# A change to a kernel

A Trainium2 kernel in raw Bass. Each change is traced through the code before it is run; then its result is given, and at the end why.

## The inputs

The reference program's inputs, by name, type and shape:

~~~text
x: float32 [4, 1024, 256]
ctx_1024: float32 [4, 77, 256]
mask_BxSxS2_bk1: bool [4, 1024, 77]
L0_attn_Wq: float32 [256, 256]
L0_attn_bq: float32 [256]
L0_attn_Wk: float32 [256, 256]
L0_attn_bk: float32 [256]
L0_attn_Wv: float32 [256, 256]
L0_attn_bv: float32 [256]
L0_attn_Wo: float32 [256, 256]
L0_attn_bo: float32 [256]
L0_attn_W_cross: float32 [16, 16, 16]
L0_attn_shift_weights: float32 [16, 8]
L0_attn_gate: float32 [16]
L0_xattn_Wq: float32 [256, 256]
L0_xattn_Wk: float32 [256, 256]
L0_xattn_Wv: float32 [256, 256]
L0_xattn_Wo: float32 [256, 256]
L0_ffn_w_gate: int32 [768, 256]
L0_ffn_w_up: int32 [768, 256]
L0_ffn_w_down: int32 [256, 768]
~~~

## The kernel

This version passes the check below. Parts that the changes do not touch are left out, as marked.

~~~python
from contextlib import ExitStack
import concourse.bass as bass
from concourse import mybir
F32 = mybir.dt.float32
F32R = mybir.dt.float32r
BF16 = mybir.dt.bfloat16
I32 = mybir.dt.int32
U8 = mybir.dt.uint8
ALU = mybir.AluOpType
ACT = mybir.ActivationFunctionType
AX = mybir.AxisListType.X
P = 128
NEG = -1.0e30
EPS = 1e-5
HG = 4
# ... lines 16 to 21 left out
def program(nc, x, ctx_t, mask_t, Wq, bq, Wk_t, bk, Wv_t, bv, Wo_t, bo, W_cross, shift_w, gate,
            xWq, xWk, xWv, xWo, gate_t, up_t, down_t, out):
    B, S, D = x.shape
    S2 = ctx_t.shape[2]
    H, HD = W_cross.shape[0], W_cross.shape[1]
    MS = shift_w.shape[1]
# ... lines 28 to 31 left out
    J = CH // P
    G = B * H // HG
    GB = H // HG
    HP = P // HD
# ... lines 36 to 39 left out
    VW = 2 * HD
    VC = HD + 1
    NKT = S // P
    NB = 3
    SCALE = float(HD) ** -0.5
    WSCALE = 1.0 / 127.0
    NCH = B * S // CH
    DT = S * H // P
    assert (D, HD, S, S2 <= SK, HG * VW, NCH) == (256, 16, 1024, True, P, 2 * B)
    def dram(name, shape, dt):
        return nc.dram_tensor(name, shape, dt, kind="Internal").ap()
    qk3 = dram("qk3", (2, B, KT, 3, P, S), BF16)
    vs = dram("vs", (G, P, NKT, VC * HG), F32)
    rd3 = dram("rd3", (B, 3, H, S), BF16)
    xq3 = dram("xq3", (B, KT, 3, P, S), BF16)
    xk3 = dram("xk3", (KT, 3, P, B * SK), BF16)
    xrd3 = dram("xrd3", (B, 3, H, S), BF16)
    xv = x.rearrange("b (h j p) d -> (b h) p j d", j=J, p=P)
    ov = out.rearrange("b (h j p) d -> (b h) p j d", j=J, p=P)
    root = ExitStack()
    with root:
        side = ["left"]
        def sb(scope, name, shape, dt=F32):
            return scope.enter_context(nc.sbuf_tensor(name, shape, dt, side=side[0]))
        def sem(name):
            return root.enter_context(nc.semaphore(name))
        def sems(name, n):
            return [sem(f"{name}{i}") for i in range(n)]
        bank = [root.enter_context(nc.psum_tensor(f"bank{i}", [P, 512], F32)) for i in range(8)]
        s_phase = sem("s_phase")
        def arrive(eng):
            eng.drain().then_inc(s_phase, 1)
        def barrier(eng, n):
            arrive(eng)
            eng.wait_ge(s_phase, 5 * n)
# ... lines 75 to 81 stand in the diff
        ones = sb(root, "ones", [P, 512], BF16)
        minus = sb(root, "minus", [2, 512], BF16)
        xres = sb(root, "xres", [P, NCH, J, D])
        wo = sb(root, "wo", [P, KT, D])
        xwq = sb(root, "xwq", [P, KT, D])
        xwo = sb(root, "xwo", [P, KT, D])
        bo_b = sb(root, "bo_b", [P, D])
        vx = sb(root, "vx", [SK, B, H, VC])
        NSUM = J + 7
        def moments(v, s_sum, c, src, stat, mom, ve, sign=1.0):
            for j in range(J):
                nc.vector.bn_stats(stat[:, j], src[:, j]).then_inc(s_sum, 1)
            v.wait_ge(s_sum, NSUM * c + J)
            even, odd = stat[:, :, 1], stat[:, :, 4]
            nc.vector.tensor_tensor(mom[:, 1], even, odd, ALU.add).then_inc(s_sum, 1)
            nc.vector.tensor_tensor(mom[:, 2], even, odd, ALU.subtract).then_inc(s_sum, 1)
            nc.vector.tensor_tensor(mom[:, 3], stat[:, :, 2], stat[:, :, 5], ALU.add).then_inc(s_sum, 1)
            v.wait_ge(s_sum, NSUM * c + J + 3)
            nc.vector.tensor_scalar(mom[:, 0], mom[:, 1], 0.5 * sign, None, ALU.mult).then_inc(s_sum, 1)
            nc.vector.scalar_tensor_tensor(mom[:, 4], mom[:, 2], 0.25, mom[:, 2], ALU.mult, ALU.mult).then_inc(s_sum, 1)
            nc.vector.tensor_scalar(mom[:, 5], mom[:, 3], 1.0 / D, EPS, ALU.mult, ALU.add).then_inc(s_sum, 1)
            v.wait_ge(s_sum, NSUM * c + J + 6)
            nc.vector.tensor_tensor(ve, mom[:, 4], mom[:, 5], ALU.add).then_inc(s_sum, 1)
        def cut_products(dst, terms):
            n = 0
            for a, b in terms:
                for i, j in ((0, 0), (0, 1), (1, 0)):
                    mm = nc.tensor.matmul(dst, a[:, i], b[:, j], start=(n == 0), stop=(n == 3 * len(terms) - 1))
                    n += 1
            return mm
        s_xb = sem("s_xb")
        qkv = root.enter_context(ExitStack())
        wq = sb(qkv, "wq", [P, 2, KT, D], F32R)
        wk = sb(qkv, "wk", [P, 2, KT, D], F32R)
        wv = sb(qkv, "wv", [P, 2, KT, D], F32R)
        qkb = sb(qkv, "qkb", [P, 2, KT])
        bv_b = sb(qkv, "bv_b", [P, D])
        n_q = sb(qkv, "n_q", [P, KT, D])
        n_k = sb(qkv, "n_k", [P, KT, D])
        n_v = sb(qkv, "n_v", [P, KT, D])
        bq_c = sb(qkv, "bq_c", [P, KT])
        wc = sb(qkv, "wc", [P, KT, HD])
        sw = sb(qkv, "sw", [P, KT, MS])
        gt = sb(qkv, "gt", [P, KT])
        ge = sb(qkv, "ge", [P, KT])
        gs = sb(qkv, "gs", [P, 2, KT])
        blk = sb(qkv, "blk", [P, P])
# ... lines 129 to 135 stand in the diff
        ve = sb(qkv, "a_ve", [P, 2, J])
        rstd = sb(qkv, "a_rstd", [P, 2, J])
        negm = sb(qkv, "a_negm", [P, 2, J])
        xn = sb(qkv, "a_xn", [P, 2, J, D])
        xnt = sb(qkv, "a_xnt", [P, 2, 2, KT, CH], F32R)
        parts = sb(qkv, "a_parts", [P, 2, 4, 3, CH], BF16)
        rest = sb(qkv, "a_rest", [P, 4, CH])
        vst = sb(qkv, "a_vst", [P, 2, GB, J, VC, HG])
        xwk = sb(qkv, "xwk", [P, KT, D])
        xwv = sb(qkv, "xwv", [P, KT, D])
        ctx = sb(qkv, "ctx", [P, KT, B * S2])
        kp = sb(qkv, "kp", [P, KT, 3, B, SK], BF16)
        kr = sb(qkv, "kr", [P, KT, B, S2])
        ldx = sems("a_ldx", NCH)
        s_gate = sem("a_gate")
        s_small = sem("a_small")
        s_nm = sem("a_nm")
        s_wq = sem("a_wq")
        s_wk = sem("a_wk")
        s_wv = sem("a_wv")
        s_ctx = sem("a_ctx")
        s_later = sem("a_later")
        s_g = sem("a_g")
        s_con = sem("a_con")
        s_a = sem("a_a")
        s_v = sem("a_v")
        s_ab = sem("a_ab")
# ... lines 163 to 191 left out
        def part_at(n, part):
            return 2 - part if n < KT else part
        def qkv_sync(sp):
            sp.dma_start(xres[:, 0], xv[0]).then_inc(ldx[0], 16)
# ... lines 196 to 212 left out
            for c in range(2, NCH):
                sp.dma_start(xres[:, c], xv[c]).then_inc(ldx[c], 16)
            for dst, src in ((wo, Wo_t), (xwq, xWq), (xwo, xWo)):
                sp.dma_start(dst[:], src.rearrange("(t p) n -> p t n", p=P)).then_inc(s_later, 16)
            sp.dma_start(bo_b[:], bo.rearrange("(a n) -> a n", a=1).to_broadcast([P, D])).then_inc(s_later, 16)
# ... lines 218 to 245 left out
        N_AHEAD = sum(AHEAD_AT.values())
        def ahead(c, w):
            at = sum(AHEAD_AT[k] for k in AHEAD_AT if k < (c, w))
# ... lines 249 to 255 left out
                self_vector(v, ahead(c, w))
        def qkv_gpsimd(g):
            nc.gpsimd.memset(blk[:], 1.0).then_inc(s_g, 1)
            nc.gpsimd.memset(tau[:], 0.0).then_inc(s_g, 1)
            nc.gpsimd.memset(ident[:], 0.0).then_inc(s_g, 1)
            nc.gpsimd.memset(mhalf[:], -0.5).then_inc(s_g, 1)
            nc.gpsimd.memset(ones[:], 1.0).then_inc(s_pad, 1)
            nc.gpsimd.memset(minus[:], -1.0).then_inc(s_pad, 1)
            g.wait_ge(s_g, 4)
            nc.gpsimd.affine_select(out=blk[:], in_=blk[:], compare_op=ALU.is_ge, fill=0.0,
                                    base=0, pattern=[[-HD, HP], [0, HD]], channel_multiplier=1).then_inc(s_g, 1)
            nc.gpsimd.affine_select(out=tau[:], in_=tau[:], compare_op=ALU.not_equal, fill=1.0,
                                    base=0, pattern=[[-1, MS], [1, P]], channel_multiplier=-1).then_inc(s_g, 1)
            nc.gpsimd.affine_select(out=ident[:], in_=ident[:], compare_op=ALU.not_equal, fill=1.0,
                                    base=0, pattern=[[-1, P]], channel_multiplier=1).then_inc(s_g, 1)
            g.wait_ge(s_g, 7)
            nc.gpsimd.affine_select(out=blk[:], in_=blk[:], compare_op=ALU.is_ge, fill=0.0,
                                    base=HD - 1, pattern=[[HD, HP], [0, HD]], channel_multiplier=-1).then_inc(s_g, 1)
            g.wait_ge(s_g, 8)
            def weight_low(raw, w, which):
                g.wait_ge(s_wh, which + 1)
                nc.gpsimd.tensor_tensor(w[:, 1], raw[:], w[:, 0].bitcast(F32), ALU.subtract).then_inc(s_kl, 1)
            nc.gpsimd.memset(kp[:], 0.0).then_inc(s_con, 1)
            power1(g, 0)
            nc.gpsimd.memset(vx[:], 0.0).then_inc(s_con, 1)
            g.wait_ge(s_con, 2)
            nc.gpsimd.memset(vx[0:S2, :, :, HD:VC], 1.0).then_inc(s_con, 1)
            weight_low(n_k, wk, 0)
            weight_low(n_v, wv, 1)
# ... lines 285 to 307 stand in the diff
                nc.gpsimd.tensor_tensor(parts[:, c % 2, n, part_at(n, 2)], rest[:, n], parts[:, c % 2, n, part_at(n, 1)],
                                        ALU.subtract).then_inc(s_lo, 1)
            for c in range(NCH):
                low(c, 0)
                low(c, 1)
                if c + 2 < NCH:
                    power1(g, c + 2)
                low(c, 2)
                low(c, 3)
            g.wait_ge(s_lo, 4 * NCH)
        def power1(g, c):
            g.wait_ge(s_sum, NSUM * (c + 1))
            need(g, s_xn, J * (c - 1))
            nc.gpsimd.tensor_tensor(rstd[:, c % 2], ve[:, c % 2], mhalf[:], ALU.pow).then_inc(s_pow, 1)
            g.wait_ge(s_pow, c + 1)
            nc.gpsimd.tensor_tensor(negm[:, c % 2], mom[:, c % 2, 0], rstd[:, c % 2], ALU.mult).then_inc(s_nm, 1)
        def qkv_vector(v):
            def stats1(c):
                v.wait_ge(ldx[c], 16)
                need(v, s_nm, c - 1)
                moments(v, s_sum, c, xres[:, c], stat[:, c % 2], mom[:, c % 2], ve[:, c % 2], -1.0)
            def turned_low(c):
                for k in range(KT):
                    v.wait_ge(s_xh, KT * c + k + 1)
                    nc.vector.tensor_tensor(xnt[:, c % 2, 1, k], bank[TB[k]][:], xnt[:, c % 2, 0, k].bitcast(F32),
                                            ALU.subtract).then_inc(s_xt, 1)
            def split(c, n):
# ... lines 335 to 337 left out
                nc.vector.scalar_tensor_tensor(rest[:, n], bank[QKB[n]][:], qkb[:, n // KT, n % KT:n % KT + 1],
                                               parts[:, u, n, part_at(n, 0)], ALU.add, ALU.subtract).then_inc(s_r, 1)
# ... lines 340 to 342 left out
            nc.vector.tensor_scalar(ge[:], ge[:], 1.0, None, ALU.add).then_inc(s_v, 1)
# ... lines 344 to 347 left out
            nc.vector.tensor_scalar(gs[:, 1, :], ge[:], -SCALE, SCALE, ALU.mult, ALU.add).then_inc(s_v, 1)
# ... lines 349 to 351 left out
            for s in range(MS):
                for t in range(KT):
                    if s == 0:
                        nc.vector.tensor_scalar(mix[:, t, :], tau[:, 0, :], sw[:, t, 0:1], None, ALU.mult).then_inc(s_v, 1)
                    else:
                        v.wait_ge(s_v, n - KT + 1)
                        nc.vector.scalar_tensor_tensor(mix[:, t, :], tau[:, s, :], sw[:, t, s:s + 1],
                                                       mix[:, t, :], ALU.mult, ALU.add).then_inc(s_v, 1)
# ... lines 360 to 364 left out
            for t in range(KT):
                v.wait_ge(s_v, n - KT + 1)
                nc.vector.scalar_tensor_tensor(
                    mix[:, t, :].rearrange("p (h g) -> p h g", h=HP),
                    wc[:, t:t + 1, :].to_broadcast([P, HP, HD]), gs[:, 0, t:t + 1],
                    mix[:, t, :].rearrange("p (h g) -> p h g", h=HP), ALU.mult, ALU.add).then_inc(s_v, 1)
# ... lines 371 to 390 left out
            for c in range(NCH):
# ... lines 392 to 401 left out
                for w in range(2):
# ... lines 403 to 405 left out
                    for i in range(2):
                        m = nc.vector.tensor_tensor(
                            vst[:, c % 2, :, 2 * w + i, 0:HD].rearrange("p g d h -> p g h d"),
                            bank[VB[w]][:, i * D:(i + 1) * D].rearrange("p (g h d) -> p g h d", g=GB, h=HG),
                            bv_b[:].rearrange("p (g h d) -> p g h d", g=GB, h=HG), ALU.add)
                    m.then_inc(s_ve, 1)
        def qkv_scalar(a):
# ... lines 413 to 417 left out
            a.dma_start(xres[:, 1], xv[1]).then_inc(ldx[1], 16)
            a.wait_ge(s_gate, 16 * KT)
            nc.scalar.activation(ge[:], gt[:], ACT.Exp, scale=-1.0).then_inc(s_a, 1)
            def normalise1(c):
# ... lines 422 to 424 left out
                for j in range(J):
                    nc.scalar.activation(xn[:, u, j], xres[:, c, j], ACT.Identity, scale=rstd[:, u, j:j + 1],
# ... lines 427 to 438 left out
            a.wait_ge(s_con, 3)
# ... lines 440 to 476 left out
        def qkv_tensor(t):
            def turn(c):
                t.wait_ge(s_xn, J * (c + 1))
                if c > NCH - 2:
                    t.wait_ge(s_mxe, ahead(c - 2, 1).stop)
# ... lines 482 to 542 left out
            t.wait_ge(s_xt, KT * NCH)
            t.wait_ge(s_r, 4 * (NCH - 1) + 1)
        def self_plan():
            mx_units, st_units, sets = [], [], []
            for half in range(2):
                for r in range(4):
                    if half:
                        mx_units += [(half, 1, r, h, 1, 0, 512, False) for h in range(HG)]
                    hb = HG // (r + 1)
                    mx_units += [(half, 2 * half, r, h, hb, half * 512, (r + 1) * P, True)
                                 for h in range(0, HG, hb)]
            for half in range(2):
                for kt in range(4 * half + 4):
                    diag = kt >= 4 * half
                    q0 = (kt % 4) * P if diag else 0
                    n = 512 - q0
                    hb = max(1, (512 // n) // 2 * 2)
                    first = len(st_units)
                    st_units += [(half, kt, h, hb, q0, n, diag) for h in range(0, HG, hb)]
                    sets.append((half, kt, first, len(st_units), kt == 0, kt == 4 * half + 3, q0, n, hb))
            return mx_units, st_units, sets
        mx_units, st_units, sets = self_plan()
        NST = len(st_units)
        n_half = sum(1 for m in mx_units if m[0] == 0)
        half_end = [max(s[3] for s in sets if s[0] == h) for h in range(2)]
        joint_end = [sets[s - s % 2 + 1][3] for s in range(len(sets))]
        ring = [("m", i) for i in range(len(mx_units))]
# ... lines 570 to 580 stand in the diff
            plan += [("p", s, -1) for s in range(len(sets)) if joint_end[s] - 1 == NST + u - LAG]
            plan += [("p", s, 0) for s in range(len(sets)) if joint_end[s] - 1 == u - LAG]
            if u == LATE:
                plan.append(("r", NMX - 1, 0))
            upto = max(0, u - LATE + 1) * (NMX - 1) // (NST - LATE)
            plan += [("r", n, 1) for n in range(at, upto)]
            at = upto
        side[0] = "right"
        stq, stk, va = [], [], []
        def place_self(scope, n):
            for i in range(len(stq), len(stq) + n):
                stq.append(sb(scope, f"stq{i}", [P, 2, HG, 512], BF16))
                stk.append(sb(scope, f"stk{i}", [P, HG, S], BF16))
                va.append(sb(scope, f"va{i}", [P, NKT, VC, HG]))
        self_right = root.enter_context(ExitStack())
        pm = sb(self_right, "pm", [P, 3, HG, 4])
        mxv = sb(self_right, "mxv", [P, HG * 4])
        mt = sb(self_right, "mt", [P, 2, 2, HG * 4], BF16)
        mrow = sb(self_right, "mrow", [2 * HG * 4, 2, 2, P], BF16)
        place_self(self_right, 2)
        side[0] = "left"
        ld = sems("b_ld", NB)
        NLD = 2 * len(Q_RUNS) + len(K_RUNS) + 1
        s_set = sems("b_set", NB)
        s_pad = sem("b_pad")
        s_mxf = sem("b_mxf")
        s_mxe = sem("b_mxe")
        s_cmb = sem("b_cmb")
        s_mt = sem("b_mt")
# ... lines 610 to 615 stand in the diff
        NOUT = 16 * (HG + 1)
        def load_self(eng, g):
            b, i, n = g // GB, g % GB, g % NB
            if g < NB:
                eng.wait_ge(s_pad, 2)
                eng.dma_start(stk[n][R:RM].rearrange("p h s -> p (h s)").rearrange("p (n s) -> p n s", s=512),
                              minus[:, None, :].to_broadcast([2, HG * S // 512, 512])).then_inc(s_set[n], 16)
            heads = slice(HG * (i % 2), HG * (i % 2 + 1))
            for slot, first, number in Q_RUNS:
                for c in range(2):
                    eng.dma_start(stq[n][HD * slot:HD * (slot + number), c],
                                  qk3[0, b, i // 2, first:first + number, :, c * 512:(c + 1) * 512]
                                  .rearrange("c (r h) s -> (c r) h s", h=HP)[:, heads]).then_inc(ld[n], 16)
            for slot, first, number in K_RUNS:
                eng.dma_start(stk[n][HD * slot:HD * (slot + number)],
                              qk3[1, b, i // 2, first:first + number]
                              .rearrange("c (r h) s -> (c r) h s", h=HP)[:, heads]).then_inc(ld[n], 16)
            eng.dma_start(va[n][:].rearrange("p n d h -> p n (d h)"), vs[g]).then_inc(ld[n], 16)
        def self_sync(sp):
            def maxima(g, c):
                sp.wait_ge(s_mxe, g * NMX + ring.index(("t", c)) + 1)
                sp.dma_start(stq[g % NB][R:RM, c].rearrange("a h q -> a (h q)"),
                             mrow[:, g % 2, c]).then_inc(md[g % 2][c], 16)
            def store(g):
                b, i = g // GB, g % GB
                sp.wait_ge(s_u, 2 * g + 2)
                for h in range(HG):
                    row = HD * (HG * (i % 2) + h)
                    sp.dma_start(oall[row:row + HD, b, i // 2],
                                 u_out[h * VW:h * VW + HD, g % 2]).then_inc(us[g % 2], 16)
                rows = S // DT * HG
                sp.dma_start(den[rows * i:rows * (i + 1), b],
                             u_out[HD:P:VW, g % 2].rearrange("a (c t) -> a c t", t=DT)).then_inc(us[g % 2], 16)
            maxima(0, 0)
            for g in range(G):
                maxima(g, 1)
                if g:
                    store(g - 1)
                    if g + NB - 1 < G:
                        sp.wait_ge(s_pv, g * NST)
                        load_self(sp, g + NB - 1)
                if g + 1 < G:
                    maxima(g + 1, 0)
                b = g // GB - 1
                if b >= 0 and g % GB == 2:
                    store_shares(sp, b)
                if b >= 0 and g % GB == 3:
                    load_shares(sp, b)
# ... lines 664 to 673 stand in the diff
            def item(g, n):
                kind, m = ring[n]
                N = g * NMX + n
                src = bank[mx_bank(N)]
                v.wait_ge(s_mxf, N + 1)
                if kind == "t":
                    nc.vector.tensor_copy(mrow[:, g % 2, m], src[0:32, 0:P // 2].bitcast(BF16)).then_inc(s_mxe, 1)
                    return
                half, k, r, h0, hb, _, w, _ = mx_units[m]
                nc.vector.tensor_reduce(pm[:, k, h0:h0 + hb, r],
                                        src[:, 0:hb * w].rearrange("p (h w) -> p h w", h=hb),
                                        AX, ALU.max).then_inc(s_mxe, 1)
                if m == n_half - 1 or m == len(mx_units) - 1:
                    parts_of_max(g, half, N)
            def parts_of_max(g, c, N):
                v.wait_ge(s_mxe, N + 1)
                m = pm[:, c].rearrange("p h r -> p (h r)")
                if c:
                    nc.vector.tensor_tensor(mxv[:], m, pm[:, 2].rearrange("p h r -> p (h r)"), ALU.max).then_inc(s_cmb, 1)
                    v.wait_ge(s_cmb, 3 * g + 2)
                    m = mxv[:]
                nc.vector.tensor_copy(mt[:, c, 0], m).then_inc(s_cmb, 1)
                v.wait_ge(s_cmb, 3 * g + (3 if c else 1))
                nc.vector.tensor_tensor(mt[:, c, 1], m, mt[:, c, 0], ALU.subtract).then_inc(s_mt, 1)
            if some:
                for n in some:
                    item(0, n)
                return
            for g in range(G):
                item(g, NMX - 1)
                if g + 1 < G:
                    for n in range(NMX - 1):
                        item(g + 1, n)
                b = g // GB - 1
                if b >= 0 and g % GB == 1:
                    shares(v, b)
            mid_early_vector(v)
        def self_scalar(a):
            def outputs(g, c):
                if c == 0:
                    need(a, us[g % 2], NOUT * (g // 2))
                a.wait_ge(s_pv, g * NST + half_end[c])
# ... lines 716 to 719 left out
            for g in range(G):
                for u, (half, kt, h0, hb, q0, n, diag) in enumerate(st_units):
                    U = g * NST + u
                    a.wait_ge(s_st, U + 1)
                    need(a, s_pv, U + 1 - NPS)
                    nc.scalar.activation(prob[:, U % NPS, 0:hb * n], bank[STB[U % NSB]][:, 0:hb * n],
                                         ACT.Exp).then_inc(s_ex, 1)
                    if u == half_end[0] + LAG + 2:
                        outputs(g, 0)
                    if g and u == LAG + 2:
                        outputs(g - 1, 1)
            outputs(G - 1, 1)
        def self_tensor(t, some):
            def maxima(g, n):
                i, N = g % NB, g * NMX + n
                kind, m = ring[n]
                dst = bank[mx_bank(N)]
                if n == 0:
                    t.wait_ge(ld[i], 16 * NLD * (g // NB + 1))
                need(t, s_mxe, N if N == N_AHEAD else N - 1 if N < N_AHEAD + 2 else N + 1 - NMB)
                if kind == "t":
                    t.wait_ge(s_mt, 2 * g + m + 1)
                    nc.tensor.transpose(dst[0:32, 0:P // 2].bitcast(BF16),
                                        mt[:, m].rearrange("p t m -> p (t m)"), identb[:]).then_inc(s_mxf, 1)
                    return
                half, k, r, h0, hb, k0, w, diag = mx_units[m]
                for h in range(hb):
                    mm = nc.tensor.matmul(dst[:, h * w:(h + 1) * w],
                                          stq[i][0:R, half, h0 + h, r * P:(r + 1) * P],
                                          stk[i][0:R, h0 + h, k0:k0 + w],
                                          start=(h == 0), stop=not diag, skip_group_check=True)
                if diag:
                    mm = nc.tensor.matmul(dst[:, 0:hb * w].rearrange("p (h w) -> p h w", h=hb)[:, :, w - P:w],
                                          identb[:], tri_q[:, 0:hb], start=False, stop=True, skip_group_check=True)
                mm.then_inc(s_mxf, 1)
            def scores(g, u):
                i, U = g % NB, g * NST + u
                half, kt, h0, hb, q0, n, diag = st_units[u]
                if g < NB and u == 0:
                    t.wait_ge(s_set[g], 16)
                if u == 0 or u == half_end[0]:
                    t.wait_ge(md[g % 2][half], 16 * (g // 2 + 1))
                need(t, s_ex, U + 1 - NSB)
                dst = bank[STB[U % NSB]]
# ... lines 764 to 779 stand in the diff
                                          start=fresh, stop=last)
                mm.then_inc(s_pv, end - first)
            if some:
                for n in some:
                    maxima(0, n)
                return
            t.wait_ge(s_r, 4 * NCH)
            t.wait_ge(s_ve, 2 * NCH)
            for g in range(G):
                for what, which, ahead in plan:
                    if g == G - 1 and what == "s" and which in EARLY:
                        if which == min(EARLY):
                            t.wait_ge(s_mxe, G * NMX)
                        EARLY[which](t)
                    if what == "s":
                        scores(g, which)
                    elif what == "p" and g + ahead >= 0:
                        products(g + ahead, which)
                    elif what == "r" and g + ahead < G:
                        maxima(g + ahead, which)
            for s in range(len(sets)):
                if joint_end[s] - 1 > NST - 1 - LAG:
                    products(G - 1, s)
        s_rd = sem("c_rd")
        s_rs = sem("c_rs")
        s_rl = sem("c_rl")
        s_bc = sem("c_bc")
        s_on = sem("c_on")
# ... lines 808 to 821 left out
        OB, QB, BB, EB = (0, 1), (4, 5), (6, 7), 2
# ... lines 823 to 830 left out
        def shares(v, b):
# ... lines 832 to 836 left out
            for part in range(2):
                v.wait_ge(s_rd, n + 2 * part + 1)
                nc.vector.tensor_copy(r3[:, q, part], den[:, b]).then_inc(s_rd, 1)
                v.wait_ge(s_rd, n + 2 * part + 2)
                if part == 0:
# ... lines 842 to 856 left out
        def project2(t, c):
            t.wait_ge(s_on, KT * (c + 1))
            for w in range(2):
                need(t, s_x1, 2 * (c - 1) + w + 1)
                for i in range(2):
                    for k in range(KT):
                        mm = nc.tensor.matmul(bank[OB[w]][:, i * D:(i + 1) * D],
                                              oall[:, c // 2, k, (c % 2) * CH + (2 * w + i) * P:(c % 2) * CH + (2 * w + i + 1) * P], wo[:, k],
                                              start=(k == 0), stop=(k == KT - 1))
                mm.then_inc(s_pj, 1)
        def sums2(v, c):
            u = c % 3
            v.wait_ge(s_xb, J * (c + 1))
            for w in range(2):
                v.wait_ge(s_pj, 2 * c + w + 1)
                x_ = xres[:, c, 2 * w:2 * w + 2].rearrange("p j d -> p (j d)")
                nc.vector.tensor_tensor(x_, bank[OB[w]][:], x_, ALU.add).then_inc(s_x1, 1)
            v.wait_ge(s_x1, 2 * c + 2)
            need(v, cs_nm, c - 2)
            moments(v, cs_sum, c, xres[:, c], cstat[:, u], cmom[:, u], cve[:, u], -1.0)
# ... lines 877 to 955 left out
        def mid_scalar(a):
            def normalise(c):
                a.wait_ge(cs_nm, c + 1)
                need(a, cs_tr, KT * (c - 1))
                for j in range(J):
                    nc.scalar.activation(cxn[:, c % 2, j], xres[:, c, j], ACT.Identity,
# ... lines 962 to 996 left out
        def mid_tensor(t):
            def turn(c):
                t.wait_ge(cs_xn, J * (c + 1))
                for k in range(KT):
                    need(t, cs_xt, KT * (c - 1) + k + 1)
                    for j in range(J):
                        mm = nc.tensor.transpose(bank[TB2[k]][:, j * P:(j + 1) * P],
                                                 cxn[:, c % 2, j, k * P:(k + 1) * P], ident[:])
                    mm.then_inc(cs_tr, 1)
            project2(t, 2)
            turn(0)
            t.wait_ge(s_u, 2 * G)
            for k in range(KT):
                spread(t, 3, k)
            for c in range(NCH):
                t.wait_ge(cs_xt, KT * (c + 1))
                for n in range(KT):
                    need(t, cs_r, KT * (c - 1) + n + 1)
                    for k in range(KT):
                        mm = nc.tensor.matmul(bank[QB[n]][:], xwq[:, k, n * P:(n + 1) * P], cxnt[:, c % 2, k],
                                              start=(k == 0), stop=(k == KT - 1))
                    mm.then_inc(cs_q, 1)
# ... lines 1019 to 1029 left out
        def cross_items(g):
# ... lines 1031 to 1044 left out
            if g + AHEAD - 1 < G:
                todo[LATE2].append(("t", g + AHEAD - 1, 1))
            if g + AHEAD < G:
# ... lines 1048 to 1055 left out
        steps2 = [cross_items(g) for g in range(G)]
# ... lines 1057 to 1061 left out
        for u in range(NST2):
            plan2.append(("s", u, 0))
            plan2 += [("p", half, -1) for half in range(2) if HG * (half + 1) - 1 == NST2 + u - LAG2]
            plan2 += [("p", half, 0) for half in range(2) if HG * (half + 1) - 1 == u - LAG2]
            plan2.append(("r", u, 0))
        XMXB, XPVB = (0, 1, 6), (2, 7)
        LEAD_AT = {(NCH - 3, KT): 3, (NCH - 2, 0): 1, (NCH - 2, 1): 2, (NCH - 2, KT): 3}
        def lead_range(c, n):
            at = sum(LEAD_AT[k] for k in sorted(LEAD_AT) if k < (c, n))
            return range(at, at + LEAD_AT.get((c, n), 0))
        N_LEAD = sum(LEAD_AT.values())
# ... lines 1073 to 1091 left out
        def load_keys(sp):
            sp.wait_ge(s_u, 2 * G)
# ... lines 1094 to 1105 left out
        def load_weight(sp, n):
            if n == 2:
                sp.wait_ge(s_fl, NPC)
            src = (gate_t, up_t, down_t)[n]
            sp.dma_start(iw[:, n % 2].rearrange("p (t n) -> p t n", n=src.shape[1]),
                         src.rearrange("(t p) n -> p t n", p=P)).then_inc(s_iw[n], 16)
# ... lines 1112 to 1141 left out
        def cross_sync(sp):
            def maxima(g, c):
                send_maxima3(sp, g, c)
            for g in range(G):
                b, i = g // GB - 1, g % GB
                if g + GB - 1 < G:
# ... lines 1148 to 1151 left out
                if g + 1 < G:
# ... lines 1153 to 1157 left out
                if g + AHEAD < G:
# ... lines 1159 to 1163 left out
            store_sums3(sp, G - 1)
# ... lines 1165 to 1168 left out
        def cross_vector(v, some):
            def item(N):
                kind, g, m = order2[N]
                src = bank[XMXB[N % NMB]]
                v.wait_ge(xs_mxf, N + 1)
                if kind == "t":
                    nc.vector.tensor_copy(xmrow[:, g % 2, m], src[0:32, 0:P // 2].bitcast(BF16)).then_inc(xs_mxe, 1)
                elif kind == "s":
                    o = sums_of(g, m)
                    nc.vector.tensor_tensor(o, src[:], o, ALU.mult).then_inc(xs_mxe, 1)
                elif kind == "o":
                    x_ = xres[:, g, 2 * m:2 * m + 2].rearrange("p j d -> p (j d)")
                    nc.vector.tensor_tensor(x_, src[:], x_, ALU.add).then_inc(xs_mxe, 1)
                else:
                    half, r = m // 4, m % 4
                    nc.vector.tensor_reduce(xpm[:, half, :, r], src[:, 0:HG * SK].rearrange("p (h w) -> p h w", h=HG),
                                            AX, ALU.max).then_inc(xs_mxe, 1)
                    if r == 3:
                        v.wait_ge(xs_mxe, N + 1)
                        top = xpm[:, half].rearrange("p h r -> p (h r)")
                        nc.vector.tensor_copy(xmt[:, half, 0], top).then_inc(xs_cmb, 1)
                        v.wait_ge(xs_cmb, 2 * g + half + 1)
                        nc.vector.tensor_tensor(xmt[:, half, 1], top, xmt[:, half, 0], ALU.subtract).then_inc(xs_mt, 1)
# ... lines 1192 to 1195 left out
            N = len(lead2)
            for g in range(G):
# ... lines 1198 to 1200 left out
                for u, due in enumerate(steps2[g]):
                    if b >= 0 and i == 1 and u == 4:
                        shares3(v, b)
                    for _ in due:
                        item(N)
                        N += 1
                if g == G - 3:
                    moments3(v, 0)
                if g == G - 2:
                    normalise3(v, 0)
        def cross_scalar(a):
# ... lines 1212 to 1217 left out
            for g in range(G):
                for u in range(NST2):
                    U = g * NST2 + u
                    a.wait_ge(xs_st, U + 1)
                    need(a, xs_pv, U + 1 - NPS2)
                    nc.scalar.activation(xprob[:, U % NPS2], bank[STB[U % NSB]][0:SK, :], ACT.Exp).then_inc(xs_ex, 1)
# ... lines 1224 to 1231 left out
            outputs(G - 1, 1)
        def cross_tensor(t, some):
            def item(N):
                kind, g, m = order2[N]
                i, b = g % GB, g // GB
                dst = bank[XMXB[N % NMB]]
# ... lines 1238 to 1240 left out
                if kind == "s":
                    t.wait_ge(s_rl2, 16 * (g // 2 + 1))
                    nc.tensor.matmul(dst[:], sel[:, m], shares_of(g), start=True, stop=True).then_inc(xs_mxf, 1)
                    return
                if kind == "o":
                    t.wait_ge(xs_mxe, place2["s", g, KT - 1] + 1)
                    project3(dst, g, m).then_inc(xs_mxf, 1)
                    return
                if kind == "t":
                    t.wait_ge(xs_mt, 2 * g + m + 1)
                    nc.tensor.transpose(dst[0:32, 0:P // 2].bitcast(BF16),
                                        xmt[:, m].rearrange("p t m -> p (t m)"), identb[:]).then_inc(xs_mxf, 1)
                    return
                for h in range(HG):
                    nc.tensor.matmul(dst[:, h * SK:(h + 1) * SK], xstq[i][0:R, m // 4, h, m % 4 * P:(m % 4 + 1) * P],
                                     xstk[0:R, i * HG + h, b], start=(h == 0), stop=False, skip_group_check=True)
                nc.tensor.matmul(dst[:, 0:HG * SK], mk[:, b, m * P:(m + 1) * P], negid[:].rearrange("k h l -> k (h l)"),
                                 start=False, stop=True, skip_group_check=True).then_inc(xs_mxf, 1)
            def scores(g, u):
                i, b, U = g % GB, g // GB, g * NST2 + u
                half, h = u // HG, u % HG
                if h == 0:
                    t.wait_ge(xmd[g % 2][half], 16 * (g // 2 + 1))
                if 1 <= U < NSB:
                    t.wait_ge(cs_r, KT * (NCH - 1) + U)
                need(t, xs_ex, U + 1 - NSB)
                dst = bank[STB[U % NSB]]
                q = slice(half * 512, half * 512 + 512)
                at = (i * HG + h) * B * SK + b * SK
                cols = min(P, H * B * SK - at)
                nc.tensor.matmul(dst[0:cols, :], xstk[:].rearrange("p h b s -> p (h b s)")[0:RM, at:at + cols],
                                 xstq[i][0:RM, half, h], start=True, stop=False, skip_group_check=True)
                nc.tensor.matmul(dst[0:cols, :], negid[:].rearrange("k h l -> k (h l)")[:, 0:cols], mk[:, b, q],
                                 start=False, stop=True, skip_group_check=True).then_inc(xs_st, 1)
            def products(g, half):
                i, b = g % GB, g // GB
                need(t, xs_u, 2 * g + half - 1)
                t.wait_ge(xs_ex, g * NST2 + HG * (half + 1))
                for h in range(HG):
                    mm = nc.tensor.matmul(bank[XPVB[half]][h * VW:h * VW + VC, :], vx[:, b, i * HG + h],
                                          xprob[:, (g * NST2 + half * HG + h) % NPS2], start=True, stop=True)
                mm.then_inc(xs_pv, HG)
# ... lines 1283 to 1292 left out
            N = len(lead2)
            for g in range(G):
                for what, which, ahead in plan2:
# ... lines 1296 to 1299 left out
                    elif what == "r":
                        for _ in steps2[g][which]:
                            item(N)
                            N += 1
            for half in range(2):
                if HG * (half + 1) - 1 > NST2 - 1 - LAG2:
                    products(G - 1, half)
# ... lines 1307 to 1345 left out
        def shares3(v, b):
# ... lines 1347 to 1351 left out
            for part in range(2):
                v.wait_ge(s_rd2, n + 2 * part + 1)
                nc.vector.tensor_copy(xr3[:, q, part], den2[:, q]).then_inc(s_rd2, 1)
                v.wait_ge(s_rd2, n + 2 * part + 2)
                if part == 0:
# ... lines 1357 to 1363 left out
        def project3(dst, c, w):
            for i in range(2):
                for k in range(KT):
                    mm = nc.tensor.matmul(dst[:, i * D:(i + 1) * D], sums_of(c, k)[:, (2 * w + i) * P:(2 * w + i + 1) * P],
                                          xwo[:, k], start=(k == 0), stop=(k == KT - 1))
            return mm
# ... lines 1370 to 1373 left out
        def moments3(v, c):
# ... lines 1375 to 1378 left out
            moments(v, es_sum, c, xres[:, c], estat[:, c % 2], emom[:, c % 2], eve[:, c % 2])
        def normalise3(v, c):
# ... lines 1381 to 1383 left out
            for j in range(J):
                nc.vector.tensor_scalar(exn[:, u, j], xres[:, c, j], emom[:, u, 0, j:j + 1], erstd[:, u, j:j + 1],
# ... lines 1386 to 1413 left out
        def ffn_vector(v):
# ... lines 1415 to 1432 left out
            def sums3(x):
                for w in range(2):
                    v.wait_ge(es_op, 2 * x + w + 1)
                    x_ = xres[:, N_LATE + x, 2 * w:2 * w + 2].rearrange("p j d -> p (j d)")
                    nc.vector.tensor_tensor(x_, bank[OB[w]][:], x_, ALU.add).then_inc(es_x2, 1)
# ... lines 1438 to 1440 left out
            for c in range(NCH):
# ... lines 1442 to 1462 left out
                if c == 0:
                    for w in range(2):
                        v.wait_ge(xus[w], NOUT * (G // 2))
                for w in range(2):
                    v.wait_ge(es_y, 2 * c + w + 1)
                    nc.vector.tensor_tensor(yo[:, c % 2, 2 * w:2 * w + 2].rearrange("p j d -> p (j d)"), bank[OB[w]][:],
                                            xres[:, c, 2 * w:2 * w + 2].rearrange("p j d -> p (j d)"),
                                            ALU.add).then_inc(es_yo, 1)
# ... lines 1471 to 1493 left out
        def ffn_tensor(t):
            def turn(c):
                t.wait_ge(es_xn, J * (c + 1))
                for k in range(KT):
                    need(t, es_xt, KT * (c - 1) + k + 1)
                    for j in range(J):
                        mm = nc.tensor.transpose(bank[TB2[k]][:, j * P:(j + 1) * P],
                                                 exn[:, c % 2, j, k * P:(k + 1) * P], ident[:])
                    mm.then_inc(es_tr, 1)
            def gate_up(c, h):
# ... lines 1504 to 1506 left out
                for w_, o in ((wg, 4), (wu, 5)):
                    mm = cut_products(bank[o + 2 * (h % 2)][:],
                                      [(w_[:, :, k, h * P:(h + 1) * P], exnt[:, c % 2, :, k]) for k in range(KT)])
                mm.then_inc(es_gu, 1)
# ... lines 1511 to 1514 left out
            def down(c):
# ... lines 1516 to 1518 left out
                for w in range(2):
                    need(t, es_yo, 2 * (c - 1) + w + 1)
                    for i in range(2):
                        tok = slice((2 * w + i) * P, (2 * w + i + 1) * P)
                        mm = cut_products(bank[OB[w]][:, i * D:(i + 1) * D],
                                          [(ht[:, c % 2, :, h, tok], wd[:, :, h]) for h in range(HT)])
                    mm.then_inc(es_y, 1)
            def down_part(c, h):
# ... lines 1527 to 1529 left out
                for w in range(2):
                    for i in range(2):
                        tok = slice((2 * w + i) * P, (2 * w + i + 1) * P)
                        for n, (x, y) in enumerate(((0, 0), (0, 1), (1, 0))):
                            mm = nc.tensor.matmul(bank[OB[w]][:, i * D:(i + 1) * D], ht[:, c % 2, x, h, tok], wd[:, y, h],
                                                  start=(h == 0 and i == 0 and n == 0),
                                                  stop=(h == HT - 1 and i == 1 and n == 2), skip_group_check=True)
                    if h == HT - 1:
                        mm.then_inc(es_y, 1)
            t.wait_ge(s_fl, 3 * NPC)
            t.wait_ge(xs_mxe, NMX2)
            t.wait_ge(xs_u, 2 * G - 1)
# ... lines 1542 to 1564 left out
        qkv.close()
        keep = root.enter_context(ExitStack())
# ... lines 1567 to 1575 left out
        self_left = root.enter_context(ExitStack())
        place_self(self_left, NB - 2)
        prob = sb(self_left, "prob", [P, NPS, 512])
# ... lines 1579 to 1581 left out
        mid_only = root.enter_context(ExitStack())
# ... lines 1583 to 1588 left out
        cross = root.enter_context(ExitStack())
# ... lines 1590 to 1598 left out
        ffn_left = root.enter_context(ExitStack())
# ... lines 1600 to 1611 left out
        cross_left = root.enter_context(ExitStack())
# ... lines 1613 to 1618 left out
        last = root.enter_context(ExitStack())
# ... lines 1620 to 1624 left out
        with nc.Block() as block:
            @block.sync
            def _(sp):
# ... lines 1628 to 1637 left out
            def _(g):
# ... lines 1639 to 1647 left out
            def _(v):
                qkv_vector(v)
                arrive(v)
                self_vector(v, range(N_AHEAD, NMX - 1))
# ... lines 1652 to 1660 left out
            def _(a):
# ... lines 1662 to 1670 left out
            def _(t):
                qkv_tensor(t)
                arrive(t)
                self_tensor(t, range(N_AHEAD, NMX - 1))
# ... lines 1675 to 1724 left out
~~~

## The check

Each version is built for the chip and then run in the instruction-level simulator with its race detector on. The run must end, and the outputs must be finite and agree with the reference within bounds. A version can fail by a data race, a semaphore race, a deadlock, NaN or inf, wrong values, a read of memory that it has not written, or a refusal by the build. The simulator fills memory that was never written with NaN and refuses most reads of bytes that still belong to an earlier tile. The race detector takes semaphore waits and drains, with what follows from them, as order. Queue order serves between TensorE's matmuls and transposes, except in the row-tile case below; on another engine it does not order a compute instruction's write after an earlier compute instruction's read, whatever the distance. It also counts as data races, when nothing orders them, two engines on one PSUM bank and 32-partition quadrant, reads included; two matmuls from different row tiles of one tiling mode into one bank and quadrant; and two Pool instructions in which different Q7 cores both read or both write the same 16 partitions, the cores being counted from each operand's start partition. A wait on an engine's compute instruction covers its earlier compute instructions. Most reads of SBUF or PSUM bytes last written under another tensor's name are refused, padding included.

## Change 1, to the kernel above

~~~diff
--- before.py
+++ after.py
@@ -75,7 +75,6 @@
         ident = sb(root, "ident", [P, P])
         identb = sb(root, "identb", [P, P], BF16)
         tri_q = sb(root, "tri_q", [P, HG, P], BF16)
-        tri_k = sb(root, "tri_k", [P, HG, P], BF16)
         negid = sb(root, "negid", [MR, HG, SK], BF16)
         sel = sb(root, "sel", [3 * H, KT, P], BF16)
         mhalf = sb(root, "mhalf", [P, J])
@@ -129,7 +128,7 @@
         tau = sb(qkv, "tau", [P, MS, P])
         mix = sb(qkv, "mix", [P, KT, P])
         ablk = sb(qkv, "ablk", [P, KT, P])
-        trif = sb(qkv, "trif", [P, 2, P])
+        trif = sb(qkv, "trif", [P, P])
         self_ = sb(qkv, "self_", [3 * H, KT, P])
         stat = sb(qkv, "a_stat", [P, 2, J, 6])
         mom = sb(qkv, "a_mom", [P, 2, 6, J])
@@ -285,23 +284,20 @@
             nc.gpsimd.memset(trif[:], 0.0).then_inc(s_con, 1)
             nc.gpsimd.memset(self_[:], 0.0).then_inc(s_con, 1)
             g.wait_ge(s_con, 5)
-            nc.gpsimd.affine_select(out=trif[:, 0, :], in_=trif[:, 0, :], compare_op=ALU.is_ge, fill=NEG,
+            nc.gpsimd.affine_select(out=trif[:], in_=trif[:], compare_op=ALU.is_ge, fill=NEG,
                                     base=0, pattern=[[-1, P]], channel_multiplier=1).then_inc(s_con, 1)
-            nc.gpsimd.affine_select(out=trif[:, 1, :], in_=trif[:, 1, :], compare_op=ALU.is_ge, fill=NEG,
-                                    base=0, pattern=[[1, P]], channel_multiplier=-1).then_inc(s_con, 1)
             for part in range(3):
                 nc.gpsimd.affine_select(out=self_[:], in_=self_[:], compare_op=ALU.not_equal, fill=1.0,
                                         base=-H * part, pattern=[[-HP, KT], [-1, HP], [0, HD]],
                                         channel_multiplier=1).then_inc(s_con, 1)
-                g.wait_ge(s_con, 8 + part)
+                g.wait_ge(s_con, 7 + part)
             power1(g, 1)
             for h in range(HG):
-                nc.gpsimd.tensor_copy(tri_q[:, h, :], trif[:, 0, :]).then_inc(s_con, 1)
-                nc.gpsimd.tensor_copy(tri_k[:, h, :], trif[:, 1, :]).then_inc(s_con, 1)
+                nc.gpsimd.tensor_copy(tri_q[:, h, :], trif[:]).then_inc(s_con, 1)
                 nc.gpsimd.tensor_scalar(negid[:, h, :], ident[0:MR, 0:SK], NEG, None, ALU.mult).then_inc(s_con, 1)
             nc.gpsimd.tensor_copy(identb[:], ident[:]).then_inc(s_con, 1)
             nc.gpsimd.tensor_copy(sel[:], self_[:]).then_inc(s_con, 1)
-            g.wait_ge(s_con, 10 + 3 * HG + 2)
+            g.wait_ge(s_con, 9 + 2 * HG + 2)
             g.wait_ge(s_kl, 2)
             def low(c, n):
                 g.wait_ge(s_m, 4 * c + n + 1)
@@ -570,11 +566,12 @@
         ring.insert(n_half + 4, ("t", 0))
         ring.append(("t", 1))
         NMX = len(ring)
-        NPS, LAG, LATE = 16, 3, 3
+        NPS, LAG, LATE = 16, 5, 3
         MXB, STB, PVB = (0, 1, 2), (3, 4, 5), (6, 7)
         NMB, NSB = len(MXB), len(STB)
         def mx_bank(N):
             return TB[N % 2] if N < N_AHEAD else MXB[N % NMB]
+        DIAG, XB = [u for u in range(NST) if st_units[u][6]], 3
         plan, at = [], 0
         for u in range(NST):
             plan.append(("s", u, 0))
@@ -610,6 +607,7 @@
         md = [sems(f"b_md{i}", 2) for i in range(2)]
         s_st = sem("b_st")
         s_ex = sem("b_ex")
+        s_sel = sem("b_sel")
         s_pv = sem("b_pv")
         s_u = sem("b_u")
         us = sems("b_us", 2)
@@ -664,10 +662,22 @@
             store(G - 1)
         def self_gpsimd(g):
             g.wait_ge(s_later, 16 * 4)
-            for c in range(NCH):
-                for j in range(J):
-                    g.wait_ge(s_mxe, 2 * NMX + 16 * (J * c + j))
-                    nc.gpsimd.tensor_tensor(xres[:, c, j], xres[:, c, j], bo_b[:], ALU.add).then_inc(s_xb, 1)
+            def no_future(gr, u):
+                half, kt, h0, hb, q0, n, diag = st_units[u]
+                U = gr * NST + u
+                g.wait_ge(s_ex, U + 1)
+                e = prob[:, U % NPS, 0:hb * n].rearrange("p (h n) -> p h n", h=hb)[:, :, 0:P]
+                nc.gpsimd.affine_select(out=e, in_=e, compare_op=ALU.is_ge, fill=0.0, base=0,
+                                        pattern=[[0, hb], [1, P]], channel_multiplier=-1).then_inc(s_sel, 1)
+            n = 0
+            for gr in range(G):
+                for u in DIAG:
+                    no_future(gr, u)
+                    if u == half_end[0] - 1 and gr:
+                        for i in range(min(XB, NCH * J - n)):
+                            nc.gpsimd.tensor_tensor(xres[:, n // J, n % J], xres[:, n // J, n % J], bo_b[:],
+                                                    ALU.add).then_inc(s_xb, 1)
+                            n += 1
             power2(g, 0)
             power2(g, 1)
         def self_vector(v, some):
@@ -764,16 +774,15 @@
                 for h in range(hb):
                     mm = nc.tensor.matmul(dst[:, h * n:(h + 1) * n],
                                           stk[i][0:RM, h0 + h, kt * P:(kt + 1) * P], stq[i][0:RM, half, h0 + h, q0:q0 + n],
-                                          start=(h == 0), stop=not diag, skip_group_check=True)
-                if diag:
-                    mm = nc.tensor.matmul(dst[:, 0:hb * n].rearrange("p (h n) -> p h n", h=hb)[:, :, 0:P],
-                                          identb[:], tri_k[:, 0:hb], start=False, stop=True, skip_group_check=True)
+                                          start=(h == 0), stop=True, skip_group_check=True)
                 mm.then_inc(s_st, 1)
             def products(g, s):
                 half, kt, first, end, fresh, last, q0, n, hb = sets[s]
                 if fresh:
                     need(t, s_u, 2 * g + half - 1)
                 t.wait_ge(s_ex, g * NST + end)
+                if st_units[end - 1][6]:
+                    t.wait_ge(s_sel, g * len(DIAG) + sum(1 for u in DIAG if u < end))
                 for h in range(HG):
                     mm = nc.tensor.matmul(bank[PVB[half]][h * VW:h * VW + VC, q0:512], va[g % NB][:, kt, :, h],
                                           prob[:, (g * NST + first + h // hb) % NPS, (h % hb) * n:(h % hb + 1) * n],
~~~

### Trace

1. Hunks in order.
   - `tri_k` is dropped and `trif` becomes [P, P].
   - One select and HG copies leave the `s_con` sequence, so its waits become 7+part and 9+2*HG+2.
   - `LAG` goes 3→5. `DIAG`, `XB` and the semaphore `s_sel` are added.
   - `self_gpsimd` now zeroes the future part of `prob` after Exp and interleaves the `xres += bo_b` adds without the `s_mxe` waits.
   - `scores` loses its mask matmul.
   - `products` gains a wait on `s_sel`.

2. `s_con` counts. The kp memset gives 1, vx 2 and the vx ones 3. The trif and self_ memsets give 4 and 5, closed by `wait_ge(s_con, 5)`. The trif select gives 6. The three self_ selects give 7, 8 and 9, each met by `7 + part`. Two copies per head over four heads give 17, then identb 18 and sel 19. The new wait is 9+8+2=19, which is exact. The tri_q copies read trif after the wait on 7, and that count includes the select. Another engine's wait on an `s_con` value above 19 would hang. The only printed one is `a.wait_ge(s_con, 3)`; lines 440-476 and others are left out.

3. Are tri_q and identb still ordered before TensorE reads them in the ahead maxima? Pool waits for 19 before any `low`, and `low` raises `s_lo`. The `qk3` stores that feed the `ld` waits need the low parts, but the storing lines are left out. The Pool side keeps its position before `low`.

4. Units. For half 0, kt0 has n=512, hb=1, 4 units. kt1 has n=384, hb=1, 4 units. kt2 has n=256, hb=2, 2 units. kt3 has n=128, hb=4, 1 unit. That makes 11. Half 1 has 16 full units, then 11 diagonal ones, so NST=38 and half_end=[11, 38]. DIAG is 0..10 and 27..37, 22 units. Set ends are 4, 8, 10, 11, 15, 19, 23, 27, 31, 35, 37, 38. Joint ends are 8, 11, 19, 27, 35, 38.

5. Is PSUM right without the mask matmul? For kt3, h=0 has start=True and clears the bank's bits. Heads 1..3 have start=False on disjoint columns, where the bits are clear, so they overwrite. The Trainium skill's PSUM page states that rule and says the last flag has no observable effect, so stop=True on every head is harmless. `skip_group_check=True` remains. All hb*n columns are written before Exp reads them.

6. Is the new mask the right triangle? In `prob` the partition is the key p and the free index is the query j. The condition is j - p >= 0 with fill 0.0, so queries at or after the key survive. Block q0=(kt%4)*128 starts at the diagonal, and `[:, :, 0:P]` covers only it. The pattern [[0, hb], [1, P]] matches the [P, hb, P] view. The operand is fp32 in SBUF, which Pool can reach. The ones column of `va` sums the zeroed values too, so the denominators agree.

7. Can Exp overflow now? The row maximum still comes from `maxima` with tri_q, hence from allowed keys only. A future score may exceed it, and fp32 Exp overflows only when the excess is near 88. With normalised inputs and SCALE 0.25 such an excess is unlikely, though the weights' size is not printed. The select replaces the value rather than multiplying it, so even a large value would not reach the products.

8. `prob` ordering. Exp U increments `s_ex`, Pool waits for U+1, selects in place and increments `s_sel`. TensorE waits for `g*22 + count(u < end)`: set 0 for 4, set 3 for 11, set 8 (end 31) for 15, set 11 for 22. Each diagonal set contains only diagonal units, so testing `end - 1` is enough. On slot reuse, Exp U needs `s_pv` >= U-15. That means unit U-16's products are complete, and they waited for its select. Thus Pool's accesses precede the overwrite too. Consecutive selects touch different slots.

9. Does LAG=5 deadlock the 16-slot ring? Products follow scores 12 (pv 8), 15 (11), 23 (19), 31 (27), then next-group u=1 (35) and u=4 (38). Scores 23 need Exp unit 20, which needs pv 5, while 11 is issued. At u=31, unit 28 needs 13, and 19 is issued. At next u=1, unit 36 needs 21, and 27 is issued. Those products need Exp 34 (pv 19) and its select, which depends only on `s_ex`. The tail test `> 32` catches joint ends 35 and 38, the sets not issued in the loop. Nothing is issued twice or lost.

10. Output waits. `outputs(g,0)` sits at scalar u=18 and needs pv 11, issued at u=15. `outputs(g-1,1)` sits at u=7 and needs pv 38, issued at u=4. Fresh set 0 at u=12 needs s_u 2g-1, and set 4 at u=23 needs 2g; both come from outputs already passed. `load_self(g+2)` waits for s_pv g*38, met after u=4 of g, and its maxima come during group g+1. `store(g-1)` follows u=7, ahead of `maxima(g+1,0)`, which is needed only by the next group's scores.

11. `EARLY` is left out. In the last group an early item that needs the store of G-2 would hang if keyed at or before u=7, where previously the limit was 5. The printed wait `s_mxe, G*NMX` only shows a key after LATE. The keys cannot be decided here.

12. The `xres` adds. The assertion leaves B free; with B=2 there are 16 adds and G=8. Groups 1..7 offer 21 places, ending in group 6 at n=16. For B=1, 9 places cover 8. Unit 10 is in DIAG, so the branch fires. Vector's first-phase reads are covered by `power1`'s `s_sum` waits, and ScalarE's by `s_ex`, whose instructions come after them. bo_b is covered by `s_later` 64, the fourth load. `sums2` still waits for `s_xb` J*(c+1).

13. Does `power2` now sit too late? It follows the last select, that of unit 37. A TensorE item before that unit needing `cs_nm` would close a cycle. The printed `turn(0)` and `project2(t, 2)` are in `mid_tensor`, after the whole group. `project2(1)` needs `s_on` 4, and `s_x1` from `sums2(0)`, which needs `s_xb` 4 and no `power2`. The printed chain stays open-ended.

14. Weighing. SBUF use falls, and `s_sel` is one more semaphore. The riskiest new access is Pool's in-place write of `prob` between Exp and the products. It is closed by `t.wait_ge(s_sel, ...)` and, for reuse, by `need(a, s_pv, U + 1 - NPS)`. What remains is unseen: the `EARLY` keys, other `s_con` waits and score magnitude, with a hang the likeliest way to fail. The forecast is a pass.

Verdict before the run: it passes the check (chance of passing: 80 in 100).

### Result

The version produced NaN or inf.

~~~text
NonfiniteError: dt.float32@bank3_set:[[512, 128], [1, 512]]_acted has 160 nonfinite elements, 0.244140625%
~~~

## Trying a fix

The `bank3` activation has 160 nonfinite values among 128 * 512 = 65536, exactly 0.244140625%. `STB[0]` is bank 3, and the values follow `ACT.Exp`. Step 7 raised this overflow but dismissed it. `scores` lost its `tri_k` matmul, while the subtracted maximum still covers allowed keys only, through `tri_q`. Future scores therefore reach Exp unbounded and likely overflow before `no_future` can zero them; the check rejects the activation itself. Using maxima over future keys could instead underflow every allowed weight. The repair must bound diagonal scores before Exp without changing allowed ones. ScalarE can compute `Relu(1 - score)` into the owned `prob` slot, then `Exp(1 - value)`, with a semaphore between. This keeps the Pool mask and avoids restoring the matmul. The cross scores retain their mask.

~~~diff
--- before.py
+++ after.py
@@ -79,4 +79,5 @@
         sel = sb(root, "sel", [3 * H, KT, P], BF16)
         mhalf = sb(root, "mhalf", [P, J])
+        exp_cap = sb(root, "exp_cap", [P, 1])
         ones = sb(root, "ones", [P, 512], BF16)
         minus = sb(root, "minus", [2, 512], BF16)
@@ -255,4 +256,5 @@
                 self_vector(v, ahead(c, w))
         def qkv_gpsimd(g):
+            nc.gpsimd.memset(exp_cap[:], 1.0)
             nc.gpsimd.memset(blk[:], 1.0).then_inc(s_g, 1)
             nc.gpsimd.memset(tau[:], 0.0).then_inc(s_g, 1)
@@ -609,4 +611,5 @@
         s_ex = sem("b_ex")
         s_sel = sem("b_sel")
+        s_cap = sem("b_cap")
         s_pv = sem("b_pv")
         s_u = sem("b_u")
@@ -733,6 +736,12 @@
                     a.wait_ge(s_st, U + 1)
                     need(a, s_pv, U + 1 - NPS)
-                    nc.scalar.activation(prob[:, U % NPS, 0:hb * n], bank[STB[U % NSB]][:, 0:hb * n],
-                                         ACT.Exp).then_inc(s_ex, 1)
+                    e = prob[:, U % NPS, 0:hb * n]
+                    if diag:
+                        nc.scalar.activation(e, bank[STB[U % NSB]][:, 0:hb * n], ACT.Relu,
+                                             scale=-1.0, bias=exp_cap[:, 0:1]).then_inc(s_cap, 1)
+                        a.wait_ge(s_cap, g * len(DIAG) + DIAG.index(u) + 1)
+                        nc.scalar.activation(e, e, ACT.Exp, scale=-1.0, bias=exp_cap[:, 0:1]).then_inc(s_ex, 1)
+                    else:
+                        nc.scalar.activation(e, bank[STB[U % NSB]][:, 0:hb * n], ACT.Exp).then_inc(s_ex, 1)
                     if u == half_end[0] + LAG + 2:
                         outputs(g, 0)
~~~

Every diagonal Exp argument is at most 1, so its result is finite; allowed scores lie near or below 0 and change only by rounding. `s_cap` gains 22 counts per group and orders the two activations. `s_ex` still releases both bank and slot, while `s_con` covers `exp_cap`. The one-element tile costs less space than `tri_k` freed. The remaining risks are the bounds on the output and a late hang in the unseen `EARLY` items, which the NaN may have hidden. A pass is likelier. Chance of passing: 77 in 100.

The patched version passed the check.

The pass confirms that bounding diagonal scores before `ACT.Exp` cures the fault, and that the unseen `EARLY` items do not hang; the patched version was not run on a chip. It does not show how large the scores were. The Pool select stays, and the `tri_k` matmul stays out. Given up are one direct Exp per diagonal unit, now two activations with a wait on `s_cap` between them, one semaphore and the `exp_cap` tile.

## Why change 1 failed

The deciding rule comes from the message: a nonfinite activation result fails even if it is later overwritten. Before the change NEG entered the bank ahead of Exp, so future weights came out 0. Harm on a chip is unclear and was not run: each future element lies in the selected first P columns, so the fill should replace it before `products`. By that reasoning the cap serves the finiteness of the activation, which the check demands, and the products would have read the same zeros for future keys without it.

The trace in hindsight. Step 7 went wrong. It reached the right place but wrote "With normalised inputs and SCALE 0.25 such an excess is unlikely, though the weights' size is not printed". That assumed a bound nothing in the printed code gives. Query 0 of the first diagonal block has one allowed key, so its subtracted maximum is a single score, and nothing printed limits how far later keys exceed it. The projections, the head mixing and the `gs` factors stand between the normalised inputs and the score.

The step then leaned on "The select replaces the value rather than multiplying it". That speaks only to the products. The printed order of Exp, `g.wait_ge(s_ex, U + 1)` and the select showed before the run that the value is written first; that the check looks at it there is known only from the message.

Step 14 named the in-place write of `prob` as the riskiest access and ranked score magnitude among leftovers. Steps 8 and 9 hold. The patched version keeps that write and still passes.

To carry over. When a causal mask moves from before an Exp to after it, check that the subtracted maximum covers the elements no longer masked. If it covers allowed keys only, the subtraction puts no upper bound on the exponents of the other keys, so a bound must come from elsewhere, and a later overwrite does not undo an inf that the check sees at the activation.
